# A change to a kernel

A Trainium2 kernel in raw Bass for eight cores. Each change is traced through the code before it is run; then its result is given, and at the end why.

## The inputs

From the reference program:

~~~python
kernel_name = 'mk_xattn_ffn_d4_seqx_r8_1b7636'
~~~

The reference program's inputs, by name, type and shape, before any split over the cores:

~~~text
x: float32 [8, 128, 128]
ctx_1024: float32 [8, 128, 128]
L0_xattn_in_proj_w: float32 [384, 128]
L0_xattn_in_proj_b: float32 [384]
L0_xattn_out_w: float32 [128, 128]
L0_xattn_out_b: float32 [128]
L0_ffn_ln_gamma: float32 [128]
L0_ffn_ln_beta: float32 [128]
L0_ffn_abel_w: float32 [128, 128]
L0_ffn_abel_b: float32 [128]
L0_ffn_moe_gate_w: float32 [128, 8]
L0_ffn_moe_gate_b: float32 [8]
L0_ffn_ew1: float32 [8, 128, 256]
L0_ffn_eb1: float32 [8, 256]
L0_ffn_ew2: float32 [8, 256, 128]
L0_ffn_eb2: float32 [8, 128]
L0_ffn_gens: float32 [3, 128, 128]
L0_ffn_gc_w: float32 [256, 1]
L0_ffn_gc_b: float32 [1]
L1_xattn_Wq: float32 [128, 128]
L1_xattn_bq: float32 [128]
L1_xattn_Wk: float32 [128, 128]
L1_xattn_bk: float32 [128]
L1_xattn_Wv: float32 [128, 128]
L1_xattn_bv: float32 [128]
L1_xattn_Wo: float32 [128, 128]
L1_xattn_bo: float32 [128]
L1_xattn_w1: float32 [64, 3]
L1_xattn_b1: float32 [64]
L1_xattn_w2: float32 [64, 64]
L1_xattn_b2: float32 [64]
L1_xattn_w3: float32 [1, 64]
L1_xattn_b3: float32 [1]
L1_ffn_w1: float32 [8, 512, 128]
L1_ffn_w2: float32 [8, 128, 256]
L1_ffn_router_w: float32 [8, 128]
L2_xattn_Wq: float32 [128, 128]
L2_xattn_Wk: float32 [128, 128]
L2_xattn_Wv: float32 [128, 128]
L2_xattn_Wo: float32 [128, 128]
L2_ffn_w_gate: float32 [512, 128]
L2_ffn_w_up: float32 [512, 128]
L2_ffn_w_down: float32 [128, 512]
L3_xattn_Wq: float32 [128, 512]
L3_xattn_Wkv: float32 [128, 1024]
L3_xattn_null_kv: float32 [2, 64]
L3_xattn_ln_q_g: float32 [512]
L3_xattn_ln_q_b: float32 [512]
L3_xattn_ln_out_g: float32 [512]
L3_xattn_ln_out_b: float32 [512]
L3_xattn_Wout: float32 [512, 128]
L3_ffn_gate_w: float32 [128, 8]
L3_ffn_gate_b: float32 [8]
L3_ffn_w1: float32 [8, 128, 512]
L3_ffn_b1: float32 [8, 512]
L3_ffn_w2: float32 [8, 512, 128]
L3_ffn_b2: float32 [8, 128]
~~~

## The kernel

This version passes the check below. Parts that the changes do not touch are left out, as marked.

~~~python
import concourse.bass as bass
from concourse import mybir
from contextlib import ExitStack
CORES = 8
T, D = 128, 128
NH, HD = 16, 8
GR, HG = 4, 4
E = 8
EPS = 1e-5
NEG = -1.0e30
LOG_T_MIN, LOG_T_MAX = -2.302585092994046, 2.302585092994046
LN2 = 0.6931471805599453
# ... lines 13 to 17 left out
ROOT = 177.0 ** 0.5
X3 = 2.0 / 3.0
X1, X2 = X3 * (1 + ROOT) / 88, X3 * (1 + ROOT) / 352
X4, X5 = (-271 + 29 * ROOT) / (315 * X3), 11 * (-1 + ROOT) / (1260 * X3)
X6, X7 = 11 * (-9 + ROOT) / (5040 * X3), (89 - ROOT) / (5040 * X3 ** 2)
Y2 = (857 - 58 * ROOT) / 630
CONST_COLS = dict(ident=128, iota8=8, mask4=4, ind16=16, causal_q=128, causal_k=128)
PARAM_COLS = dict(
    l0_wq=128, l0_wk=128, l0_wv=128, l0_bq=1, l0_bk=1, l0_bv=1,
# ... lines 27 to 32 left out
LOADS = [("l0_wq", "l0_bv"), ("l0_wo", "gc_b"), ("l1_wq", "l1_gate"), ("l2_wq", "null_v"), ("l2_wg", "l2_wd"),
# ... lines 34 to 43 left out
CONST_AT, CONST_N = places(CONST_COLS)
PARAM_AT, PARAM_N = places(PARAM_COLS)
ROW_AT, ROW_N = places(ROW_COLS)
def build(nc, x_in, ctx_in, gens_in, consts_in, params_in, rows_in, moe0_in, moe1_in, moe2_in, out):
# ... lines 48 to 52 left out
    with ctx:
# ... lines 54 to 58 left out
        ctxT = sb("ctxT", [D, T])
        consts = sb("consts", [128, CONST_N])
        params = sb("params", [128, PARAM_N])
        rows = sb("rows", [1, ROW_N])
        moe0 = sb("moe0", [128, E * sum(MOE_W[0])])
        moe1 = sb("moe1", [128, E * sum(MOE_W[1])])
        moe2 = sb("moe2", [128, E // 2 * sum(MOE_W[2])])
        assert E * sum(MOE_W[0]) == E // 2 * sum(MOE_W[2])
        def experts_of(tile, m):
            return tile[:].rearrange("p (e n) -> p e n", n=sum(MOE_W[m]))
# ... lines 69 to 73 left out
        gen, gen2, lift, mid, high, scaled, pw = [early[:, k].rearrange("p (a g n) -> p a g n", a=2, g=3) for k in range(7)]
        pws = [pw, lift]
        late = early[:].rearrange("p k n -> p (k n)")
        def const(name):
            at, n = CONST_AT[name]
            return consts[:, at:at + n]
        def par(name, lo=0, n=None):
            at, width = PARAM_AT[name]
            return params[:, at + lo:at + (width if n is None else lo + n)]
        def row(name, lo=0, n=None):
            at, width = ROW_AT[name]
            return rows[:, at + lo:at + (width if n is None else lo + n)]
# ... lines 86 to 98 left out
        kT = sb("kT", [D, 3, T])
        V = sb("V", [T, 3, D])
        Km = sb("Km", [D, HG * T])
# ... lines 102 to 105 left out
        def head_columns(half, first):
            at = half * 8 * 128 + first
# ... lines 108 to 167 left out
        o3T = blocks(Km[:])
# ... lines 169 to 175 left out
        bank = [ctx.enter_context(nc.psum_tensor(f"bank{i}", [128, 512], fp32)) for i in range(8)]
        xnT_at, q_at, oT_at, lg_at = slice(0, 128), slice(128, 256), slice(256, 384), slice(384, 384 + E)
        x_loaded, ctx_loaded, consts_loaded, masks_loaded, gens_loaded, rows_loaded, stored = [sem(n) for n in (
            "x_loaded", "ctx_loaded", "consts_loaded", "masks_loaded", "gens_loaded", "rows_loaded", "stored")]
        params_loaded = [sem(f"params_loaded{i}") for i in range(len(LOADS))]
# ... lines 181 to 186 left out
        kv_ps, k_ready, km_ready, v_ready = [sem(n) for n in ("kv_ps", "k_ready", "km_ready", "v_ready")]
# ... lines 188 to 193 left out
        gen_ps, gen2_ready, lift_ready, mid_ready, pw_ready, sq_ps, sq_ready = [sem(n) for n in (
            "gen_ps", "gen2_ready", "lift_ready", "mid_ready", "pw_ready", "sq_ps", "sq_ready")]
        turn_ready = sem("turn_ready")
        high_summed, low_summed = sem("high_summed"), sem("low_summed")
# ... lines 198 to 213 left out
        kT3_ps, kmax_ready, ekT_ready, ek_ps, ek_ready, v3_ps, v3_ready, ctx_ps, bd_ready, null_ready, null_made = [
            sem(n) for n in ("kT3_ps", "kmax_ready", "ekT_ready", "ek_ps", "ek_ready", "v3_ps", "v3_ready", "ctx_ps",
                             "bd_ready", "null_ready", "null_made")]
        lno_ps, lno_ready, q3_ps, qs_ready, qe_ready, qeT_ps, qeT_ready, o3_ps, o3_ready, o3T_ps, o3T_ready, y3_ps = [sem(n) for n in (
            "lno_ps", "lno_ready", "q3_ps", "qs_ready", "qe_ready", "qeT_ps", "qeT_ready", "o3_ps", "o3_ready", "o3T_ps", "o3T_ready", "y3_ps")]
        block = ctx.enter_context(nc.Block())
        HALVES = [slice(0, INNER // 2), slice(INNER // 2, INNER)]
        HEAD_HALVES = [slice(0, LH // 2), slice(LH // 2, LH)]
# ... lines 222 to 227 stand in the diff
        TURN = {0: 1, 1: 2, 2: 3, 3: 4, 4: 5, 6: 6, 7: 7}
        CHUNKS = [w2 // 128 for _, w2, _ in MOE_W]
        S_BANKS = [[0, 1, 2, 5], [0, 1, 2, 3], [0, 1, 2, 3]]
        UP_RING = [[0, 1], [0, 1, 5, 3], [0, 1, 2, 3]]
        DOWN_BANKS = [[2, 3, 2, 3, 2, 3, 2, 7], [6, 7, 2], [6, 7]]
        up_at = lambda m, e: bank[UP_RING[m][e % len(UP_RING[m])]]
        down_at = lambda m, e: bank[DOWN_BANKS[m][e % len(DOWN_BANKS[m])]][:, 0:D]
        AV_BANKS = [[2, 5], [5, 3], [1, 2]]
# ... lines 236 to 244 left out
        def _(sp):
            def load_params(n):
                first, last = LOADS[n]
                lo, hi = PARAM_AT[first][0], sum(PARAM_AT[last])
                sp.dma_start(params[:, lo:hi], params_in[:, lo:hi]).then_inc(params_loaded[n], 16)
            def load_experts(m):
                for i in range(E // EXPERTS_PER_LOAD):
                    e = slice(EXPERTS_PER_LOAD * i, EXPERTS_PER_LOAD * (i + 1))
                    place, to = experts_of([moe0, moe1, moe2][m], m), e
                    if m == 2 and i >= E // EXPERTS_PER_LOAD // 2:
                        sp.wait_ge(down_ps[0], E)
# ... lines 256 to 265 stand in the diff
            load_params(2)
            load_params(3)
            load_experts(0)
            sp.dma_start(consts[:, masks:CONST_N], consts_in[:, masks:CONST_N]).then_inc(masks_loaded, 16)
            load_experts(1)
            load_params(4)
            load_params(5)
            load_experts(2)
            sp.wait_ge(x_ready, 8)
            sp.dma_start(out, x[:]).then_inc(stored, 16)
            sp.wait_ge(stored, 16)
        @block.gpsimd
        def _(pool):
            steps = [0]
            def link(ins):
                steps[0] += 1
                ins.then_inc(pchain, 1)
                pool.wait_ge(pchain, steps[0])
# ... lines 284 to 294 left out
            for half in range(2):
                nc.gpsimd.memset(head_columns(half, 64 * (1 - half)), 1.0).then_inc(vz_made, 1)
            def value_columns(K):
                pool.wait_ge(v_ready, K + 1)
                if K:
                    pool.wait_ge(av_done, 2 * K)
                for half in range(2):
                    last = nc.gpsimd.tensor_copy(head_columns(half, 64 * half),
# ... lines 303 to 309 stand in the diff
                return nc.gpsimd.tensor_tensor(dst.rearrange("p (s t) -> p s t", s=HG), src.unsqueeze(1).broadcast_to([D, HG, T]),
                                               const("mask4").unsqueeze(2).broadcast_to([D, HG, T]), ALU.mult)
            def weight_quant(k):
                w = par(("l2_wg", "l2_wu", "l2_wd")[k])
                link(nc.gpsimd.tensor_scalar(wr[:, 0], w, wsc[:, 1, k:k + 1], MAGIC, ALU.mult, ALU.add))
                link(nc.gpsimd.tensor_scalar(wr[:, 1], wr[:, 0], MAGIC, 1.0, ALU.subtract, ALU.min))
                nc.gpsimd.tensor_scalar(wq[:, k, :], wr[:, 1], -1.0, None, ALU.max).then_inc(wq_ready, 1)
                pool.wait_ge(wq_ready, k + 1)
            pool.wait_ge(neghalf_made, 1)
            deviation(0)
            pool.wait_ge(consts_loaded, 16)
            pool.wait_ge(gens_loaded, 16)
            link(nc.gpsimd.tensor_scalar(flat(scaled), flat(gen), X5 / X4 * SCALED, 0.0, ALU.mult, ALU.add))
            link(nc.gpsimd.tensor_tensor(flat(high), flat(scaled), idt6, ALU.add))
# ... lines 324 to 332 stand in the diff
            pool.wait_ge(params_loaded[1], 16)
            nc.gpsimd.tensor_scalar(gammac[:], par("ln_gamma"), (1.0 + EPS) ** -0.5, None, ALU.mult).then_inc(gamma_made, 1)
            deviation(1)
            pool.wait_ge(mv_ready, 1)
            pool.wait_ge(x_ready, 1)
            link(nc.gpsimd.tensor_tensor(rstd[:, 8:9], veps[:, 8:9], neghalf[:], ALU.pow))
            link(nc.gpsimd.tensor_scalar(xres[:, 0], x[:], mv[:, 1, 0:1], rstd[:, 8:9], ALU.subtract, ALU.mult))
# ... lines 340 to 346 left out
            nc.gpsimd.tensor_copy(causq[:], const("causal_q"))
# ... lines 348 to 353 left out
            nc.gpsimd.tensor_tensor(nullpart, km[:, 3].unsqueeze(2).broadcast_to([128, BLOCKS, LD]),
                                    par("null_v").unsqueeze(1).broadcast_to([128, BLOCKS, LD]), ALU.mult).then_inc(null_made, 1)
# ... lines 356 to 365 left out
            pool.wait_ge(params_loaded[5], 16)
            nc.gpsimd.tensor_tensor(gwo, par("l3_wo").rearrange("p (j d) -> p j d", j=BLOCKS),
                                    par("lno_g").unsqueeze(2).broadcast_to([128, BLOCKS, D]), ALU.mult).then_inc(gwo_made, 1)
# ... lines 369 to 372 left out
        def _(act):
            copy = lambda dst, src: nc.scalar.activation(dst, src, ACT.Copy)
            def norm_turned(n):
                act.wait_ge(xnT_ps, TURN[n])
                src = bank[4][:, xnT_at]
                if n in (3, 7):
                    copy(rstd_row[:], src).then_inc(centred_ready, 1)
                else:
# ... lines 381 to 406 stand in the diff
                    copy(rstd_row[:], bank[RSTD_BANKS[2 * K]][:, 0:T]).then_inc(rstd_row_ready, 1)
                else:
                    act.wait_ge(q_ps, 1)
                if K == 1:
                    keys_values(2, 3)
                    act.wait_ge(q_scaled, 1)
                    nc.scalar.activation(qT[:, 0], qscaled[:], ACT.Identity, bias=par("l1_bq"),
                                         accum_out=qsum[:]).then_inc(q_ready, 1)
                    linear_keys()
                    for r in range(GR):
                        act.wait_ge(nms_ready, r + 1)
                        for h in range(HG * r, HG * (r + 1)):
                            if h == NH - 2:
                                last.then_inc(stat_half, 1)
                            last = nc.scalar.activation(Ein[:, T * h:T * (h + 1)],
                                                        bank[S_BANKS[1][r]][:, T * (h % HG):T * (h % HG + 1)],
                                                        ACT.Exp, scale=HG_SCALE, bias=nms[:, h:h + 1],
# ... lines 424 to 426 left out
                    for k in range(2):
                        act.wait_ge(mlp_ps, k + 1)
                        nc.scalar.activation(tmlp[:, k, :], bank[4][0:64, NH * k:NH * (k + 1)], ACT.Gelu,
                                             bias=par(f"t_b{k + 1}")[0:64]).then_inc(mlp_ready, 1)
# ... lines 431 to 434 left out
                    nc.scalar.activation(tinv[:], logt[:], ACT.Exp, scale=-1.0, bias=negln2[:]).then_inc(tinv_ready, 1)
                    act.wait_ge(tinv_ready, 1)
                    for h in range(HG):
                        nc.scalar.activation(Ex[:, T * h:T * (h + 1)], bank[ST_BANKS[1][0]][:, T * h:T * (h + 1)], ACT.Exp,
                                             scale=tinv[:, h:h + 1]).then_inc(head_exp_ready, 1)
                    for r in range(1, GR):
                        cols = slice(HG * T * r, HG * T * (r + 1))
                        act.wait_ge(ein_ready, r)
                        last = nc.scalar.activation(Ex[:, cols], Ein[:, cols], ACT.Exp)
# ... lines 444 to 450 stand in the diff
                            copy(gen2[:, a], bank[6 + a][:, 0:384].rearrange("p (g n) -> p g n", g=3)).then_inc(gen2_ready, 1)
                    for r in range(GR):
                        act.wait_ge(st_ps, GR * K + r + 1)
                        if K and r == 0:
                            act.wait_ge(av_done, 2 * K)
                        nc.scalar.activation(Ex[:, HG * T * r:HG * T * (r + 1)], bank[ST_BANKS[K][r]][:], ACT.Exp,
                                             scale=HG_SCALE).then_inc(exp_ready, 1)
# ... lines 458 to 462 left out
            def linear_keys():
                act.wait_ge(kmax_ready, 3)
                for j in range(BLOCKS):
                    nc.scalar.activation(EkT[:, j], bank[6][:, T * j:T * (j + 1)], ACT.Exp, bias=km[:, 1, j:j + 1],
                                         accum_out=km[:, 2, j:j + 1])
                nc.scalar.activation(km[:, 3], km[:, 0], ACT.Exp).then_inc(ekT_ready, 1)
            def experts(m):
                if m:
                    norm_turned([1, 3, 7][m])
                def router():
                    act.wait_ge(gap_ready, m + 1)
                    if m == 1:
                        nc.scalar.activation(pr[:], lg[:, 1], ACT.Exp, bias=sm[:, 1, 0:1],
# ... lines 476 to 482 left out
                for e in range(E):
# ... lines 484 to 494 left out
                    else:
                        bias_at = sum(MOE_W[m][:2])
                        for c in range(CHUNKS[m]):
                            last = nc.scalar.activation(hs[:, e % RING, 128 * c:128 * (c + 1)], src[:, 128 * c:128 * (c + 1)],
                                                        ACT.Gelu, bias=expert(m, e)[:, bias_at + c:bias_at + c + 1])
# ... lines 500 to 506 left out
                    if m == 1 and 2 <= e < 5:
                        act.wait_ge(params_loaded[4], 16)
                        nc.scalar.activation([qs, qe, o3][e - 2], par(("l2_wg", "l2_wu", "l2_wd")[e - 2]), ACT.Abs,
# ... lines 510 to 523 left out
            def linear_attention():
                norm_turned(6)
                act.wait_ge(lno_ps, 1)
                copy(lno, bank[6][:, 0:256].rearrange("p (k n) -> p k n", k=2)).then_inc(lno_ready, 1)
                for i, c in enumerate(HALVES):
                    act.wait_ge(qs_ready, i + 1)
                    nc.scalar.activation(qe[:, c], qs[:, c], ACT.Exp).then_inc(qe_ready, 1)
                for i, c in enumerate(HALVES):
                    act.wait_ge(qeT_ps, i + 1)
                    copy(qeT.rearrange("p j t -> p (j t)")[:, c], bank[QET_BANKS[i]][:, c]).then_inc(qeT_ready, 1)
                for i, c in enumerate(HALVES):
# ... lines 535 to 540 stand in the diff
            squared_half(0, 0)
            squared_half(0, 1).then_inc(sq_ready, 1)
            experts(0)
            act.wait_ge(v3_ps, 1)
            copy(V3, bank[7][:]).then_inc(v3_ready, 1)
            attention(1)
            experts(1)
            attention(2)
# ... lines 549 to 552 left out
        def _(dve):
            steps = [0]
            def link(ins):
                steps[0] += 1
                ins.then_inc(dchain, 1)
                dve.wait_ge(dchain, steps[0])
# ... lines 559 to 562 left out
            mask = const("mask4").unsqueeze(2).broadcast_to([128, HG, T])
            def layer_norm(n):
                src = out_of(n // 2) if n in (1, 3, 5) else x[:]
                link(nc.vector.bn_stats(bn[:], src))
                link(nc.vector.bn_aggr(mv[:, n], bn[:]))
                if n == 6:
                    nc.vector.tensor_scalar(xn[:, n], x[:], mv[:, n, 0:1], None, ALU.subtract).then_inc(xn_ready, 1)
                    link(nc.vector.tensor_scalar(ve3[:, 2:3], mv[:, n, 1:2], EPS, EPS, ALU.add, ALU.mult))
                    return
                shift = EPS ** 2 / (1.0 + EPS) if n == 1 else EPS
                nc.vector.tensor_scalar(veps[:, n:n + 1], mv[:, n, 1:2], shift, None, ALU.add).then_inc(veps_ready, 1)
# ... lines 574 to 580 stand in the diff
                        residual(1)
                    if n in (3, 7):
                        dve.wait_ge(rstd_ps, RSTD_ROWS[n])
                        dve.wait_ge(centred_ready, 1 if n == 3 else 2)
                        nc.vector.tensor_tensor(xnT[:, n], rstd_row[:], bank[RSTD_BANKS[n]][:, 0:T],
                                                ALU.mult).then_inc(xnT_ready, 1)
                    return
                dve.wait_ge(rstd_ready, n + 1 if n < 6 else n)
                nc.vector.tensor_scalar(xn[:, n], src, mv[:, n, 0:1], rstd[:, n:n + 1], ALU.subtract,
                                        ALU.mult).then_inc(xn_ready, 1)
            def series_fourth():
                dve.wait_ge(gens_loaded, 16)
                dve.wait_ge(gen2_ready, 2)
                nc.vector.scalar_tensor_tensor(flat(lift), flat(gen), X1 / (X2 * SCALED), flat(gen2), ALU.mult,
# ... lines 595 to 607 stand in the diff
                nc.vector.scalar_tensor_tensor(pw[:, a], bank[6 + a][:, 0:384].rearrange("p (g n) -> p g n", g=3), X4 * FOURTH,
                                               pw[:, a], ALU.mult, ALU.add).then_inc(pw_ready, 1)
            def squared(k, a=0):
                power = pws[(k + 1) % 2]
                if k < SQUARINGS - 1:
                    dve.wait_ge(sq_ps, 2 * k + a + 1)
                    last = nc.vector.tensor_copy(power[:, a], bank[6 + a][:, 0:384].rearrange("p (g n) -> p g n", g=3))
                    if a == 0:
# ... lines 616 to 622 left out
            def rotation_step(k):
                dve.wait_ge(sq_ps, 2 * SQUARINGS + k)
                nc.vector.tensor_copy([rot23, rot][k][:, 0:D], bank[6][:, 0:128]).then_inc(sq_ready, 1)
                if k == 1:
                    dve.wait_ge(sq_ready, SQUARINGS + 2)
                    nc.vector.scalar_tensor_tensor(gjunk[:, 1], rot[:, 0:D], 1.0, par("gc_m"), ALU.mult, ALU.mult,
                                                   accum_out=rot[:, D:D + 1]).then_inc(sq_ready, 1)
            def attention(K):
                layer_norm(2 * K)
                if K == 0:
                    dve.wait_ge(consts_loaded, 16)
# ... lines 634 to 650 left out
                else:
                    for r in range(GR):
                        dve.wait_ge(s_ps, GR * K + r + 1)
                        nc.vector.tensor_reduce(negmb[:, K, HG * r:HG * (r + 1)],
                                                bank[S_BANKS[K][r]][:].rearrange("p (s t) -> p s t", s=HG), AX.X, ALU.max,
                                                negate=True).then_inc(max_ready, 1)
                if K == 0:
                    series_fourth()
                for half in range(2):
                    dve.wait_ge(av_done, 2 * K + half + 1)
                    mine, other = slice(64 * half, 64 * half + 64), slice(64 - 64 * half, 128 - 64 * half)
                    link(nc.vector.reciprocal(rinv[mine], av_at(K, half)[other]))
                    last = nc.vector.tensor_tensor(oT[mine, K], av_at(K, half)[mine], rinv[mine], ALU.mult)
                    if K == 0 and half == 0:
# ... lines 665 to 671 stand in the diff
                nc.vector.tensor_copy(x[:], out_of(K)).then_inc(x_ready, 1)
            def link_x(ins):
                sums[0] += 1
                ins.then_inc(x_ready, 1)
                dve.wait_ge(x_ready, sums[0])
# ... lines 677 to 685 stand in the diff
                    for h in range(first, end):
                        e = Ein[:, T * h:T * (h + 1)]
                        last = nc.vector.scalar_tensor_tensor(Ex[:, T * h:T * (h + 1)], e, 1.0, e, ALU.mult, ALU.mult,
# ... lines 689 to 695 stand in the diff
                    link(nc.vector.tensor_reduce(negF[:, heads], scores.rearrange("p (s t) -> p s t", t=T), AX.X, ALU.max,
                                                 negate=True))
                    return nc.vector.tensor_scalar(nms[:, heads], negF[:, heads], HG_SCALE, None, ALU.mult)
                def maxima(r):
                    dve.wait_ge(s_ps, GR + r + 1)
                    maxima_of(slice(HG * r, HG * (r + 1)), bank[S_BANKS[1][r]][:]).then_inc(nms_ready, 1)
                maxima(0)
                maxima(1)
                maxima(2)
                squares(0, HG)
                maxima(3)
                squares(HG, 2 * HG)
                squares(2 * HG, 3 * HG)
                nc.vector.tensor_copy(negmb[:, 1], negF[:]).then_inc(max_ready, GR)
                nc.vector.tensor_scalar(F[:, 1], negF[:], -HG_SCALE / T, None, ALU.mult)
                squares(NH - HG, NH - 2)
# ... lines 712 to 727 left out
                for r in range(1, GR):
                    dve.wait_ge(st_ps, GR + r + 1)
                    nc.vector.tensor_tensor(Ein[:, HG * T * r:HG * T * (r + 1)].rearrange("p (s t) -> p s t", s=HG),
                                            bank[ST_BANKS[1][r]][:].rearrange("p (s t) -> p s t", s=HG),
                                            tinv[:, HG * r:HG * (r + 1)].unsqueeze(2).broadcast_to([128, HG, T]),
                                            ALU.mult).then_inc(ein_ready, 1)
                linear_context()
            def linear_key_maxima():
                dve.wait_ge(kT3_ps, 1)
                dve.wait_ge(params_loaded[3], 16)
                nc.vector.tensor_reduce(km[:, 0], bank[6][:].rearrange("p (j t) -> p j t", j=BLOCKS), AX.X,
                                        ALU.max).then_inc(kmax_ready, 1)
            def linear_key_shift():
                dve.wait_ge(kmax_ready, 1)
                link(nc.vector.tensor_tensor(km[:, 0], km[:, 0], par("null_k"), ALU.max))
                nc.vector.tensor_scalar(km[:, 1], km[:, 0], -1.0, None, ALU.mult).then_inc(kmax_ready, 1)
                dve.wait_ge(kmax_ready, 2)
                nc.vector.tensor_tensor(km[:, 0], par("null_k"), km[:, 1], ALU.add).then_inc(kmax_ready, 1)
# ... lines 746 to 750 left out
            def linear_context():
# ... lines 752 to 756 left out
                    last = nc.vector.tensor_tensor(Bs[rr], bank[6][rr].rearrange("p (j e) -> p j e", j=BLOCKS)[:, :, rr],
                                                   nullpart[rr], ALU.add)
                link(last)
                for s in range(2):
                    rr = slice(64 * s, 64 * s + 64)
                    last = nc.vector.tensor_tensor(Bd[rr, :, rr], Bs[rr],
                                                   km[rr, 4].unsqueeze(2).broadcast_to([64, BLOCKS, LD]), ALU.mult)
                last.then_inc(bd_ready, 1)
# ... lines 765 to 770 stand in the diff
                                            ALU.add).then_inc(xnT_ready, 1)
                gate_scores(m)
                lag = LAG[1]
                if m == 1:
                    for t in range(2):
                        gated_first(t)
                        gated(t)
                    top_softmax(1, lambda: gated_first(2), lambda: gated(2))
# ... lines 779 to 781 left out
                if m == 0:
                    dve.wait_ge(abel_ready, 1)
                    link(nc.vector.scalar_tensor_tensor(gjunk[:, 0], abel[:, 0], 1.0, par("gc_a"), ALU.mult, ALU.mult,
                                                        accum_out=gz[:, 0:1]))
                    nc.vector.tensor_scalar(gz[:, 1:2], gz[:, 0:1], par("gc_b"), 0.5, ALU.add, ALU.mult).then_inc(gz_ready, 1)
                for t in range(E + (lag if m == 1 else 0)):
# ... lines 788 to 792 left out
                    if e >= 0:
# ... lines 794 to 804 left out
                        elif e == 0 and m != 1:
                            nc.vector.tensor_scalar(into, down_at(m, e), w, None, ALU.mult).then_inc(acc_done[m], 1)
                        elif e < (LATE if m == 0 else E) - 1:
                            nc.vector.scalar_tensor_tensor(into, down_at(m, e), w, x[:] if e == 0 else before, ALU.mult,
                                                           ALU.add).then_inc(acc_done[m], 1)
                        elif m == 0:
# ... lines 811 to 817 left out
                    elif m == 0 and e < 2 * SQUARINGS - 3:
# ... lines 819 to 848 left out
            def gate_scores(m):
# ... lines 850 to 855 left out
                else:
                    link(nc.vector.tensor_tensor(lg[:, m], src, par("l0_gate_b" if m == 0 else "l3_gate_b"), ALU.add))
                    link(nc.vector.max(mx[:, m], lg[:, m]))
                    nc.vector.tensor_tensor(s[:, 0:1], mx[:, m, 1:2], mx[:, m, 0:1], ALU.subtract).then_inc(gap_ready, 1)
            def top_softmax(m, first, second):
# ... lines 861 to 863 left out
                first()
# ... lines 865 to 869 left out
            def gate_weights(m, first=None, second=None):
                s = sm[:, m]
                found = signal(nc.vector.max_index(ix[:, m], mx[:, m], lg[:, m]))
                if first:
                    first()
# ... lines 875 to 932 left out
            def linear_attention():
                layer_norm(6)
                dve.wait_ge(params_loaded[5], 16)
# ... lines 936 to 942 left out
                for i, c in enumerate(HALVES):
                    last = nc.vector.scalar_tensor_tensor(qg[:, 0, c], bank[i][:, c], mv3[:, 0, 0:1], par("lnq_g")[:, c],
# ... lines 945 to 947 left out
                normed = [signal(nc.vector.scalar_tensor_tensor(qg[:, 1, c], qg[:, 0, c], rs3[:, 0:1], par("lnq_b")[:, c], ALU.mult,
# ... lines 949 to 953 left out
                for i, h in enumerate(HEAD_HALVES):
                    dve.wait_ge(dchain, topped[i])
                    nc.vector.tensor_tensor(heads(qs)[:, h], heads(qg[:, 1])[:, h],
                                            qh[:, 0, h].unsqueeze(2).broadcast_to([T, LH // 2, LD]),
# ... lines 958 to 961 left out
                for i, h in enumerate(HEAD_HALVES):
                    dve.wait_ge(o3_ps, i + 1)
                    nc.vector.tensor_tensor(heads(o3)[:, h], heads(bank[O3_BANKS[i]][:])[:, h],
                                            qh[:, 2, h].unsqueeze(2).broadcast_to([T, LH // 2, LD]), ALU.mult).then_inc(o3_ready, 1)
# ... lines 966 to 978 left out
            dve.wait_ge(params_loaded[1], 16)
# ... lines 980 to 987 left out
        def _(pe):
            mm = nc.tensor.matmul
            def keys_values(K, ps):
                wk, wv = par(f"l{K}_wk"), par(f"l{K}_wv")
                if K == 0:
                    pe.wait_ge(ctx_loaded, 16)
                    pe.wait_ge(params_loaded[0], 16)
                mm(bank[ps][:, 0:128], wk, ctxT[:], start=True, stop=True)
                mm(bank[ps][:, 128:256], ctxT[:], wv, start=True, stop=True).then_inc(kv_ps, 1)
            def turn_norm(n):
                pe.wait_ge(xn_ready, n + 1)
                nc.tensor.transpose(bank[4][:, xnT_at], xn[:, n], ident).then_inc(xnT_ps, 1)
            def scale_row(n):
                pe.wait_ge(rstd_ready, n + 1 if n < 6 else n)
                mm(bank[RSTD_BANKS[n]][:, 0:T], rstd[:, n:n + 1].broadcast_to([T, D]), ident, start=True,
                   stop=True).then_inc(rstd_ps, 1)
            def attention(K):
# ... lines 1005 to 1010 stand in the diff
                    scale_row(2 * K)
                pe.wait_ge(xnT_ready, TURN[2 * K])
                mm(bank[4][:, q_at], par(f"l{K}_wq"), xnT[:, 2 * K], start=True, stop=True).then_inc(q_ps, 1)
                if K == 1:
                    keep_clock(4, 5)
                if K == 0:
                    pe.wait_ge(gens_loaded, 16)
                    product_half(gen, gen, 6, 0).then_inc(gen_ps, 1)
# ... lines 1019 to 1021 left out
                def scores(r):
                    rr = slice(32 * r, 32 * r + 32)
                    dst = bank[S_BANKS[K][r]]
                    mm(dst[:], qT[rr, K // 2], Km[rr], start=K < 2, stop=True).then_inc(s_ps, 1)
                def scores_turned(*groups):
                    for s in range(HG):
                        cols = slice(T * s, T * (s + 1))
                        for r in groups:
                            rr = slice(32 * r, 32 * r + 32)
                            mm(bank[ST_BANKS[K][r]][:, cols], Km[rr, cols], qT[rr, K // 2], start=K < 2 and s == 0,
                               stop=True, skip_group_check=True)
                def less_maxima(r):
                    pe.wait_ge(max_ready, g + r + 1)
                    dst = bank[ST_BANKS[K][r]]
                    for s in range(HG):
                        h = HG * r + s
                        last = mm(dst[:, T * s:T * (s + 1)], negmb[:, K, h:h + 1].broadcast_to([T, T]), identb[:],
                                  start=False, stop=True, skip_group_check=True)
                    last.then_inc(st_ps, 1)
                def values(r):
# ... lines 1042 to 1045 left out
                    for h in range(HG * r, HG * (r + 1)):
# ... lines 1047 to 1054 left out
                pe.wait_ge(km_ready, K + 1)
                if K == 1:
# ... lines 1057 to 1068 left out
                    keep_clock(2, 5)
                    pe.wait_ge(feat_ready, 1)
                    for a in range(3):
                        last = mm(bank[4][0:64, 0:NH], par("t_w1", 64 * a, 64), F[:, a], start=a == 0, stop=a == 2)
                    last.then_inc(mlp_ps, 1)
                    pe.wait_ge(mlp_ready, 1)
                    mm(bank[4][0:64, NH:2 * NH], par("t_w2")[0:64], tmlp[:, 0], start=True, stop=True).then_inc(mlp_ps, 1)
                    keep_clock(1, 5)
                    mm(bank[5][:, 0:NH], ones[0:1], par("t_b3")[0:1].broadcast_to([1, NH]), start=True, stop=False)
                    pe.wait_ge(mlp_ready, 2)
                    mm(bank[5][:, 0:NH], par("t_w3")[0:64], tmlp[:, 1], start=False, stop=True).then_inc(mlp_ps, 1)
# ... lines 1080 to 1085 left out
                    keep_clock(2, 3)
                    for r in range(GR):
                        values(r)
                elif K == 0:
# ... lines 1090 to 1094 left out
                    for k in range(3):
                        last = nc.tensor.transpose(bank[7][:, 128 * k:128 * (k + 1)], gen2[:, 0, k, :], ident)
                    last.then_inc(gen_ps, 1)
# ... lines 1098 to 1106 left out
                    product(gen2, lift, 6).then_inc(gen_ps, 1)
# ... lines 1108 to 1120 left out
                    values(2)
                    values(3)
                if K < 2:
                    pe.wait_ge(rows_loaded, 16)
                    pe.wait_ge(params_loaded[1], 16)
                    mm(out_of(K), par(f"l{K}_bv").broadcast_to([D, T]), par(f"l{K}_wo"), start=True, stop=False)
                    mm(out_of(K), ones[0:1, 0:T], row(f"l{K}_bo"), start=False, stop=False)
                pe.wait_ge(x_loaded, 16) if K == 0 else pe.wait_ge(x_ready, 2 * K)
# ... lines 1129 to 1138 stand in the diff
                mm(bank[ST_BANKS[2][r]][:], identb[:], causk[:].unsqueeze(1).broadcast_to([128, HG, T]), start=True, stop=True)
            def keep_clock(n, ps=7):
                for _ in range(n):
                    mm(bank[ps][:, 0:128], ones[:], ones[:], start=True, stop=True)
            def linear_keys():
                pe.wait_ge(params_loaded[3], 16)
                for j in range(BLOCKS):
                    last = mm(bank[6][:, T * j:T * (j + 1)], par("l3_wk", 128 * j, 128), ctxT[:], start=True, stop=True)
                last.then_inc(kT3_ps, 1)
            def linear_values():
                pe.wait_ge(params_loaded[3], 16)
                mm(bank[7][:], ctxT[:], par("l3_wv"), start=True, stop=True).then_inc(v3_ps, 1)
            def product_half(left, right, ps, a):
                for k in range(3):
                    last = mm(bank[ps + a][:, 128 * k:128 * k + 128], left[:, 1 - a, k, :], right[:, a, k, :], start=True,
                              stop=True)
                return last
            def product(left, right, ps):
                product_half(left, right, ps, 0)
                return product_half(left, right, ps, 1)
            def squaring(k, halves=(0,)):
                power = pws[k % 2]
                if k:
                    pe.wait_ge(sq_ready, k)
                else:
                    pe.wait_ge(pw_ready, 2)
                if k < SQUARINGS - 1:
                    for a in halves:
                        product_half(power, power, 6, a).then_inc(sq_ps, 1)
                else:
                    for a, i in ((1, 0), (1, 1), (0, 2)):
                        last = mm(bank[6 + a][:, 128 * i:128 * i + 128], power[:, 1 - a, i, :], power[:, a, i, :], start=True,
                                  stop=True)
                    last.then_inc(sq_ps, 1)
# ... lines 1173 to 1177 left out
            def rotation_step(k):
                pe.wait_ge(sq_ready, SQUARINGS + k)
                mm(bank[6][:, 0:128], pw[:, 1, 1 - k, :], pw[:, 0, 2, :] if k == 0 else rot23[:], start=True,
                   stop=True).then_inc(sq_ps, 1)
            def experts(m):
                n = [1, 3, 7][m]
                turn_norm(n)
                if m:
# ... lines 1186 to 1192 stand in the diff
                    mm(bank[4][:, lg_at], xnT[:, n], par(["l0_gate", "l1_gate", "l3_gate"][m]), start=True,
                       stop=True).then_inc(lg_ps, 1)
                if m == 0:
# ... lines 1196 to 1201 stand in the diff
                        pe.wait_ge(moe_loaded[m][e // EXPERTS_PER_LOAD], 16)
                    if e >= ring:
                        pe.wait_ge(h_ready[m], e - ring + 1)
                    for c in range(w1 // 128):
                        cols = slice(128 * c, 128 * (c + 1))
                        last = mm(up_at(m, e)[:, cols], expert(m, e)[:, cols], xnT[:, n], start=True, stop=True)
                    last.then_inc(up_ps[m], 1)
                def down(e):
# ... lines 1210 to 1222 left out
                def router_turned():
                    pe.wait_ge(wgt_ready, m + 1)
                    if m == 0:
                        pe.wait_ge(abel_ready, 1)
                        for i in range(2):
                            mm(bank[4][:, T * i:T * (i + 1)], wgt[:, 0, LATE + i:LATE + i + 1].broadcast_to([T, D]), ident,
                               start=True, stop=True)
                    nc.tensor.transpose(bank[4][0:E, oT_at], wgt[:, m], ident).then_inc(wT_ps, 1)
                def second_biases():
                    pe.wait_ge(wT_ready, 1 if m == 0 else 2)
                    mm(bank[5][:, 0:D], wT[:], par("l0_b2" if m == 0 else "l3_b2")[0:E], start=True, stop=True).then_inc(bias_ps, 1)
                lag = LAG[m]
                for t in range(E + lag):
# ... lines 1236 to 1245 left out
                    if m == 0 and t < 2 * SQUARINGS - 3:
                        (turned if t % 2 else squaring)((t + 2) // 2 if t % 2 == 0 else (t + 1) // 2)
                    elif m == 0 and t < 2 * SQUARINGS - 1:
# ... lines 1249 to 1261 left out
            def bit_ffn():
                pe.wait_ge(xq_ready, 1)
                nc.tensor.transpose(bank[4][:].bitcast(bf16)[:, 0:T], xq[:], identb[:]).then_inc(xqT_ps, 1)
                keep_clock(1)
# ... lines 1266 to 1269 left out
                keep_clock(14)
# ... lines 1271 to 1275 left out
                keep_clock(2)
# ... lines 1277 to 1282 left out
            def linear_attention():
                turn_norm(6)
                keep_clock(2)
                pe.wait_ge(params_loaded[5], 16)
                pe.wait_ge(xnT_ready, TURN[6])
                for i, c in enumerate(HALVES):
                    mm(bank[i][:, c], xnT[:, 6], par("l3_wq")[:, c], start=True, stop=True).then_inc(q3_ps, 1)
                pe.wait_ge(gwo_made, 1)
                for j in range(BLOCKS):
                    mm(bank[6][:, 0:128], par("lno_b", j, 1).broadcast_to([128, T]), par("l3_wo", 128 * j, 128),
# ... lines 1293 to 1296 left out
                keep_clock(9)
# ... lines 1298 to 1303 left out
                keep_clock(1)
# ... lines 1305 to 1310 left out
                keep_clock(1)
                for j in range(BLOCKS):
                    cols = slice(128 * j, 128 * (j + 1))
                    pe.wait_ge(o3_ready, j // 2 + 1)
                    turned = nc.tensor.transpose(bank[O3T_BANKS[j // 2]][:, cols], o3[:, cols], ident)
                    if j % 2:
                        turned.then_inc(o3T_ps, 1)
                keep_clock(1)
                for j in range(BLOCKS):
                    pe.wait_ge(o3T_ready, j // 2 + 1)
# ... lines 1321 to 1332 stand in the diff
            keys_values(2, 3)
            attention(1)
            keep_clock(5)
            experts(1)
            pe.wait_ge(caus_made, 1)
            for r in (0, 1, 3):
                causal(r)
# ... lines 1340 to 1345 left out
            keep_clock(10)
            bit_ffn()
            keep_clock(6)
            linear_attention()
            keep_clock(7)
            experts(2)
def kernel(**inputs):
# ... lines 1353 to 1361 left out
    def wide(v, k=128):
        return np.broadcast_to(np.reshape(v, (1, -1)), (k, v.size))
# ... lines 1364 to 1372 left out
    p["l0_bq"], p["l0_bk"], p["l0_bv"] = col(b[0:D]), col(b[D:2 * D]), col(b[2 * D:])
# ... lines 1374 to 1383 left out
    p["t_w3"] = pad(np.broadcast_to(g["L1_xattn_w3"].T, (64, 128)))
# ... lines 1385 to 1395 left out
    params = np.concatenate([p[name] for name in PARAM_COLS], axis=1)
# ... lines 1397 to 1400 left out
    c = dict(ident=np.eye(128), iota8=np.broadcast_to(np.arange(8), (128, 8)),
             mask4=(part[:, None] // HD % HG == np.arange(HG)), ind16=(part[:, None] // HD == np.arange(NH)),
             causal_q=np.where(part[None, :] > part[:, None], NEG, 0.0),
             causal_k=np.where(part[:, None] > part[None, :], NEG, 0.0))
    consts = np.concatenate([c[name].astype(np.float32) for name in CONST_COLS], axis=1)
    def first(w1):
# ... lines 1407 to 1413 left out
    shared = dict(
        gens_in=np.stack([gens, gens.transpose(0, 2, 1)]).transpose(2, 0, 1, 3),
        consts_in=consts, params_in=params, rows_in=rows,
        moe0_in=np.concatenate([first(g["L0_ffn_ew1"]), second(g["L0_ffn_ew2"]), first_bias(g["L0_ffn_eb1"])], axis=2),
        moe1_in=np.concatenate([first(g["L1_ffn_w1"].transpose(0, 2, 1)), second(g["L1_ffn_w2"].transpose(0, 2, 1))], axis=2),
        moe2_in=np.concatenate([first(g["L3_ffn_w1"]), second(g["L3_ffn_w2"]), first_bias(g["L3_ffn_b1"])], axis=2))
    shared = {k: np.ascontiguousarray(a) for k, a in shared.items()}
    in_maps = [dict(x_in=np.ascontiguousarray(g["x"][i]), ctx_in=np.ascontiguousarray(g["ctx_1024"][i].T), **shared)
# ... lines 1422 to 1428 left out
~~~

## The check

Each version is built for the chip and then run in the instruction-level simulator with its race detector on. The run must end, and the outputs must be finite and agree with the reference within bounds. A version can fail by a data race, a semaphore race, a deadlock, NaN or inf, wrong values, a read of memory that it has not written, or a refusal by the build. The simulator fills memory that was never written with NaN and refuses most reads of bytes that still belong to an earlier tile.

## Change 1, to the kernel above

~~~diff
--- before.py
+++ after.py
@@ -222,6 +222,7 @@
         QET_BANKS, O3_BANKS, O3T_BANKS = [1, 0], [2, 4], [3, 1]
         SCALED = 2.0 ** -SQUARINGS
         FOURTH = X2 * SCALED ** 4
+        masks = CONST_AT["causal_q"][0]
         idt6 = ident.unsqueeze(1).broadcast_to([128, 6, 128])
         def flat(a):
             return a.rearrange("p a g n -> p (a g) n")
@@ -256,10 +257,6 @@
                         place, to = experts_of(moe0, 2), slice(e.start - E // 2, e.stop - E // 2)
                     sp.dma_start(place[:, to, :], moe_in[m][:, e, :]).then_inc(moe_loaded[m][i], 16)
             sp.dma_start(x[:], x_in).then_inc(x_loaded, 16)
-            masks = CONST_AT["causal_q"][0]
-            sp.dma_start(ctxT[:], ctx_in).then_inc(ctx_loaded, 16)
-            load_params(0)
-            sp.dma_start(consts[:, 0:masks], consts_in[:, 0:masks]).then_inc(consts_loaded, 16)
             sp.dma_start(gen, gens_in).then_inc(gens_loaded, 16)
             sp.dma_start(rows[:], rows_in).then_inc(rows_loaded, 16)
             load_params(1)
@@ -303,7 +300,7 @@
                                                  V[:, K, 64 * half:64 * half + 64].rearrange("p (h d) -> p h d", d=HD))
                 last.then_inc(vz_ready, 1)
             def head_keys(K):
-                pool.wait_ge(k_ready, K + 1)
+                pool.wait_ge(k_ready, K)
                 pool.wait_ge(st_ps, GR * K)
                 in_group(Km[:], kT[:, K]).then_inc(km_ready, 1)
             def in_group(dst, src):
@@ -324,9 +321,9 @@
             value_columns(0)
             pool.wait_ge(gen2_ready, 2)
             link(nc.gpsimd.tensor_scalar(flat(scaled), flat(gen2), X6 / X4 * SCALED ** 2, 0.0, ALU.mult, ALU.add))
-            link(nc.gpsimd.tensor_tensor(flat(high), flat(scaled), flat(high), ALU.add))
-            nc.gpsimd.tensor_scalar(flat(scaled), flat(gen), SCALED, 0.0, ALU.mult, ALU.add).then_inc(high_summed, 1)
+            nc.gpsimd.tensor_tensor(flat(high), flat(scaled), flat(high), ALU.add).then_inc(high_summed, 1)
             pool.wait_ge(high_summed, 1)
+            link(nc.gpsimd.tensor_scalar(flat(scaled), flat(gen), SCALED, 0.0, ALU.mult, ALU.add))
             link(nc.gpsimd.tensor_tensor(flat(pw), flat(scaled), idt6, ALU.add))
             link(nc.gpsimd.tensor_scalar(flat(scaled), flat(gen2), Y2 * SCALED ** 2, 0.0, ALU.mult, ALU.add))
             nc.gpsimd.tensor_tensor(flat(pw), flat(scaled), flat(pw), ALU.add).then_inc(low_summed, 1)
@@ -381,26 +378,19 @@
                     copy(xnT[:, n], src).then_inc(xnT_ready, 1)
             def keys_values(K, ps):
                 act.wait_ge(kv_ps, K + 1)
-                if K == 0:
-                    act.wait_ge(params_loaded[0], 16)
                 if K == 1:
                     act.wait_ge(params_loaded[2], 16)
                 if K == 2:
                     copy(kT[:, K], bank[ps][:, 0:128]).then_inc(k_ready, 1)
-                elif K == 1:
+                else:
                     nc.scalar.activation(kT[:, K], bank[ps][:, 0:128], ACT.Identity, bias=par(f"l{K}_bk"),
                                          accum_out=ksum[:]).then_inc(k_ready, 1)
-                else:
-                    nc.scalar.activation(kT[:, K], bank[ps][:, 0:128], ACT.Identity, bias=par(f"l{K}_bk")).then_inc(k_ready, 1)
-                if K:
-                    values_copied(K, ps)
+                values_copied(K, ps)
             def values_copied(K, ps):
                 copy(V[:, K], bank[ps][:, 128:256]).then_inc(v_ready, 1)
             def attention(K):
                 if K != 1:
                     norm_turned(2 * K)
-                if K == 0:
-                    keys_values(0, 3)
                 src = bank[4][:, q_at]
                 if K:
                     act.wait_ge(rstd_ps, RSTD_ROWS[2 * K])
@@ -444,7 +434,9 @@
                         last.then_inc(exp_ready, 2 if r == 1 else 1)
                 else:
                     if K == 0:
+                        act.wait_ge(params_loaded[0], 16)
                         nc.scalar.activation(qT[:, 0], src, ACT.Identity, bias=par("l0_bq")).then_inc(q_ready, 1)
+                        act.wait_ge(km_ready, 1)
                         values_copied(0, 3)
                         for a in range(2):
                             act.wait_ge(gen_ps, a + 1)
@@ -535,6 +527,11 @@
                     act.wait_ge(o3T_ps, i + 1)
                     copy(o3T.rearrange("p j t -> p (j t)")[:, c], bank[O3T_BANKS[i]][:, c]).then_inc(o3T_ready, 1)
                 act.preload_act_table(ACT.Gelu)
+            first, last = LOADS[0]
+            lo, hi = PARAM_AT[first][0], sum(PARAM_AT[last])
+            act.dma_start(consts[:, 0:masks], consts_in[:, 0:masks]).then_inc(consts_loaded, 16)
+            act.dma_start(ctxT[:], ctx_in).then_inc(ctx_loaded, 16)
+            act.dma_start(params[:, lo:hi], params_in[:, lo:hi]).then_inc(params_loaded[0], 16)
             act.preload_act_table(ACT.Exp)
             attention(0)
             keys_values(1, 2)
@@ -574,7 +571,7 @@
                 if n == 1:
                     nc.vector.tensor_scalar(veps[:, 8:9], mv[:, 1, 1:2], EPS, None, ALU.add).then_inc(mv_ready, 1)
                     residual(0)
-                    series_sum(1)
+                    series_sum(0)
                 if n in (2, 3, 4, 5, 7):
                     nc.vector.tensor_scalar(xn[:, n], src, mv[:, n, 0:1], None, ALU.subtract).then_inc(xn_ready, 1)
                     if n == 3:
@@ -595,13 +592,17 @@
                                                ALU.add).then_inc(lift_ready, 1)
             def halves(ps):
                 return [(a, bank[ps + a][:, 0:384].rearrange("p (g n) -> p g n", g=3)) for a in range(2)]
+            def series_mid(a):
+                nc.vector.scalar_tensor_tensor(mid[:, a], gen2[:, a], X3 * SCALED ** 2 / FOURTH, halves(6)[a][1], ALU.mult, ALU.add)
+            def series_high(a):
+                nc.vector.scalar_tensor_tensor(high[:, a], halves(6)[a][1], X7 / X4 * FOURTH, high[:, a], ALU.mult,
+                                               ALU.add).then_inc(mid_ready, 1)
             def series_eighth():
                 dve.wait_ge(gen_ps, 3)
                 dve.wait_ge(high_summed, 1)
-                for a, fourth in halves(6):
-                    nc.vector.scalar_tensor_tensor(mid[:, a], gen2[:, a], X3 * SCALED ** 2 / FOURTH, fourth, ALU.mult, ALU.add)
-                    last = nc.vector.scalar_tensor_tensor(high[:, a], fourth, X7 / X4 * FOURTH, high[:, a], ALU.mult, ALU.add)
-                last.then_inc(mid_ready, 1)
+                series_mid(1)
+                series_high(0)
+                series_mid(0)
             def series_sum(a):
                 dve.wait_ge(gen_ps, 4 + a)
                 dve.wait_ge(low_summed, 1)
@@ -665,7 +666,7 @@
                         series_eighth()
                 last.then_inc(oT_ready, 1)
                 if K == 0:
-                    series_sum(0)
+                    series_high(1)
                 dve.wait_ge(out_ps, K + 1)
             def residual(K):
                 sums[0] += 1
@@ -677,9 +678,10 @@
             sums = [0]
             def masked_keys():
                 dve.wait_ge(params_loaded[0], 16)
-                dve.wait_ge(k_ready, 1)
-                nc.vector.tensor_tensor(Km[:].rearrange("p (s t) -> p s t", s=HG), kT[:, 0].unsqueeze(1).broadcast_to([D, HG, T]),
-                                        mask, ALU.mult).then_inc(km_ready, 1)
+                dve.wait_ge(kv_ps, 1)
+                nc.vector.scalar_tensor_tensor(Km[:].rearrange("p (s t) -> p s t", s=HG),
+                                               bank[3][:, 0:128].unsqueeze(1).broadcast_to([D, HG, T]), par("l0_bk"), mask,
+                                               ALU.add, ALU.mult).then_inc(km_ready, 1)
             def statistics():
                 def squares(first, end):
                     dve.wait_ge(stat_half, 1) if end == NH - 2 else dve.wait_ge(stat_ready, (end - 1) // HG + 1)
@@ -689,7 +691,7 @@
                                                               accum_out=zsum[:, 1, h:h + 1])
                     return last
                 dve.wait_ge(q_ready, 2)
-                dve.wait_ge(k_ready, 2)
+                dve.wait_ge(k_ready, 1)
                 link(nc.vector.tensor_scalar(F[:, 0], const("ind16"), qsum[:], ksum[:], ALU.mult, ALU.mult))
                 nc.vector.tensor_scalar(F[:, 0], F[:, 0], HG_SCALE / (T * T), None, ALU.mult)
                 def maxima_of(heads, scores):
@@ -765,6 +767,7 @@
             def experts(m):
                 layer_norm([1, 3, 7][m])
                 if m == 0:
+                    series_sum(1)
                     dve.wait_ge(xnT_ps, TURN[1])
                     dve.wait_ge(gamma_made, 1)
                     nc.vector.tensor_scalar(xnT[:, 1], bank[4][:, xnT_at], gammac[:], par("ln_beta"), ALU.mult,
@@ -1005,6 +1008,7 @@
                 g = GR * K
                 turn_norm(2 * K)
                 if K == 0:
+                    keep_clock(3)
                     keys_values(0, 3)
                 else:
                     keep_clock(1, 5)
@@ -1129,10 +1133,12 @@
                 mm(out_of(K), ident, x[:], start=K == 2, stop=False)
                 if K == 0:
                     pe.wait_ge(mid_ready, 1)
-                    for a in range(2):
-                        product_half(mid, high, 6, a).then_inc(gen_ps, 1)
+                    product_half(mid, high, 6, 0).then_inc(gen_ps, 1)
                 pe.wait_ge(oT_ready, K + 1)
                 mm(out_of(K), oT[:, K], par(f"l{K}_wo"), start=False, stop=True).then_inc(out_ps, 1)
+                if K == 0:
+                    pe.wait_ge(mid_ready, 2)
+                    product_half(mid, high, 6, 1).then_inc(gen_ps, 1)
             def causal(r):
                 mm(bank[S_BANKS[2][r]][:], identb[:], causq[:].unsqueeze(1).broadcast_to([128, HG, T]), start=True, stop=False)
             def causal_turned(r):
@@ -1186,7 +1192,7 @@
                     scale_row(n)
                     keep_clock(1)
                 else:
-                    squaring(0, (1,))
+                    squaring(0)
                 pe.wait_ge(xnT_ready, TURN[n])
                 w1 = MOE_W[m][0]
                 def router():
@@ -1196,6 +1202,7 @@
                     router()
                     mm(bank[5][:, 0:128], ones[0:1, 0:T], row("abel_b"), start=True, stop=False)
                     mm(bank[5][:, 0:128], xnT[:, n], par("abel_w"), start=False, stop=True).then_inc(abel_ps, 1)
+                    squaring(0, (1,))
                 def up(e):
                     ring = len(UP_RING[m])
                     if e % EXPERTS_PER_LOAD == 0:
@@ -1321,12 +1328,11 @@
                     last = mm(bank[5][:, 0:128], o3T[:, j], gwo[:, j], start=j == 0, stop=j == BLOCKS - 1)
                 last.then_inc(y3_ps, 1)
             pe.wait_ge(ones_made, 1)
-            keep_clock(17)
+            keep_clock(10)
             pe.wait_ge(consts_loaded, 16)
             attention(0)
             pe.wait_ge(params_loaded[2], 16)
             keys_values(1, 2)
-            squaring(0)
             experts(0)
             linear_keys()
             linear_values()
~~~

### Trace

1. The diff, hunk by hunk.
 - `masks` moves up to the build scope.
 - SP loses its loads of ctxT, params group 0 and the front of consts.
 - Pool `head_keys(K)` waits `k_ready` K instead of K+1. In the series code, `high_summed` moves from the `scaled` write to the `high` write.
 - ACT `keys_values` drops the K=0 case, and its K=0 call goes. `values_copied(0, 3)` is now preceded by `km_ready` 1, and the bq bias by `params_loaded[0]`. ACT issues the three DMAs at its start.
 - DVE `layer_norm(1)` calls `series_sum(0)`, and `series_sum(1)` moves to `experts(0)`. `series_eighth` is split into mid(1), high(0), mid(0), with high(1) after `oT_ready`. `masked_keys` reads bank 3 directly. `statistics` waits `k_ready` 1.
 - PE adds `keep_clock(3)` on bank 7. The mid×high product is split: half 0 into bank 6 before the output matmul, half 1 into bank 7 after it. `squaring(0)` moves into `experts(0)`, its second half after abel. The warm-up goes from 17 to 10.

2. Loads. ACT runs `act.dma_start(consts[:, 0:masks], ...)`, with `masks` bound in the enclosing scope before the block functions. ACT may issue plain DMAs through hardware descriptor generation. SP still uses `masks` for `consts[:, masks:CONST_N]`, and that column range is disjoint. Each semaphore keeps one DMA with one increment of 16. The three loads precede `attention(0)` on ACT and wait on nothing, so no cycle forms here.

3. `k_ready` count. The only increments left come from `keys_values(1, 2)`, giving 1, and `keys_values(2, 3)`, giving 2. Pool `head_keys(1)` waits 1 and `head_keys(2)` waits 2. `statistics` waits 1, and that increment comes with the accumulation into `ksum`. The counts agree.

4. Bank 3 at K=0. PE writes columns 0:128 and 128:256 and then increments `kv_ps`. DVE waits `kv_ps` 1 and reads bank 3 in `masked_keys`. Could ACT read the same bank at that time, a collision? ACT has `act.wait_ge(km_ready, 1)` before `values_copied(0, 3)`, and `km_ready` is raised by that DVE instruction. Pool's `head_keys(1)` cannot supply the first count, since it waits `st_ps` 4, which needs the K=0 scores. Removing ACT's K=0 `keys_values` took its `kv_ps` wait away, but `km_ready` 1 implies `kv_ps` 1.

5. Operands of the new `masked_keys`. One tensor input is in PSUM, the other is `mask` in SBUF, and the scalar `par("l0_bk")` is [128, 1]. Only one tensor input comes from PSUM, so it is legal. `params_loaded[0]` is waited on in the same function. The call site and its consts wait are partly left out; `attention(0)` on DVE shows a `consts_loaded` wait.

6. ACT's bias `par("l0_bq")` is covered by the new `act.wait_ge(params_loaded[0], 16)`.

7. Pool's series. `high` is written with `high_summed`, Pool waits for it, then overwrites `scaled` under `link`, and the next read of `scaled` comes after the link wait. The input read of `scaled` by the `high` instruction finished before the rewrite. DVE waits `high_summed` 1 before touching `high`, now the exact producer. Nothing is open.

8. `series_eighth`. DVE waits `gen_ps` 3, the product `product(gen2, lift, 6)`, which lies in bank 6 (a=0) and bank 7 (a=1). The instructions are then:
 - mid(1): reads bank 7, writes `mid[:, 1]`.
 - high(0): reads bank 6, writes `high[:, 0]`, increments `mid_ready` to 1.
 - mid(0): reads `halves(6)[0][1]`, which is bank 6 columns 0:384, and writes `mid[:, 0]`. It carries no increment.

9. The consumer on PE is `pe.wait_ge(mid_ready, 1)` followed by `product_half(mid, high, 6, 0)`. That uses `left[:, 1 - a]` = `mid[:, 1]` and `right[:, a]` = `high[:, 0]`, and writes `bank[6 + 0]` columns 0:384. The inputs are ready at `mid_ready` 1: high(0) is the signal and mid(1) precedes it on the DVE's strict FIFO. The output is another matter: the same bank 6 columns are still to be read by mid(0), which comes after the increment.

10. Does another wait order mid(0) before that write? Going back on PE from the product: `ident, x[:]` into `out_of(0)` after `x_loaded`, then the bias matmuls after `rows_loaded` and `params_loaded[1]`, then `values(2)`, `values(3)`. The DVE reaches `series_eighth` inside the `half == 0` trip. The next DVE signal known to follow mid(0) is `last.then_inc(oT_ready, 1)` after half 1, and PE waits `oT_ready` only after the product. A DVE signal issued before `series_eighth` cannot cover mid(0). So nothing that PE has waited on implies that mid(0) has read bank 6.

11. The removed form had the single increment on the last high, after all four reads of banks 6 and 7, so it covered both. The new form signals one bank 6 read too early. When PE has already parked at the wait, its matmul starts while mid(0) reads the same bank in all quadrants. The Trainium skill's PSUM page says a TensorE write against a VectorE read on one bank and quadrant raises a collision. The values could also be taken after overwrite.

12. Half 1: PE waits `mid_ready` 2, raised by high(1), the last reader of bank 7 here. mid(0), which half 1 reads, precedes it in DVE order. This one closes.

13. Series sums. `gen_ps` 4 is half 0 and `gen_ps` 5 is half 1. `series_sum(0)` waits 4, and `series_sum(1)` waits 5 in `experts(0)`. PE's half 1 needs only `mid_ready` 2, raised before DVE waits `out_ps`. `squaring(0)` waits `pw_ready` 2, raised by `series_sum(1)`, whose waits are already met by PE work ahead of it. PE's `turn_norm(1)` needs `xn_ready`, which DVE issues before. No deadlock appears, and the bank 6/7 reads end before squaring writes.

14. `keep_clock(3)` writes bank 7 before any series product on the same in-order PE queue. The shorter warm-up only alters timing.

15. Weighing. The load moves, `k_ready` renumbering and bank 3 handover hold. The unordered pair is DVE mid(0) reading bank 6 against PE's half 0 product writing bank 6 after `mid_ready` 1. It is missing on every schedule, so the race detector should report it before any wrong value is compared. The forecast is a data race.

Verdict before the run: it fails with a data race (chance of passing: 4 in 100).

### Result

The version failed with a data race.

~~~text
PsumBankConflict: PSUM bank conflict (core 0): PE WRITE(bank6) and the earlier DVE READ(bank6) both use PSUM bank 6, partitions 0-31, and nothing orders them: the earlier instruction is DVE instruction #16 and engine PE is only synchronized with DVE instructions through #15.
Prior Instruction I-468 : DVE TensorScalarPtr out=[dt.float32@early_set+2304:[[5376, 128], [1, 384]]] in=[dt.float32@early_set+768:[[5376, 128], [1, 384]], 6299.716964172836, dt.float32@bank6_set:[[512, 128], [1, 384]]] op0=AluOpType.mult reverse0=False op1=AluOpType.add reverse1=False apply_transpose=False is_tensor_scalar_addr=False is_scalar_tensor_tensor=True is_tensor_tensor_scan=False negate_second_output=False 
Current Instruction I-1069 :  PE Matmult wait:S[mid_ready]>=1 out=[dt.float32@bank6_set:[[512, 128], [1, 128]]] in=[dt.float32@early_set+3072:[[5376, 128], [1, 128]], dt.float32@early_set+2688:[[5376, 128], [1, 128]]] start_tensor_calc=True stop_tensor_calc=True tile_size=(128, 128) tile_position=(0, 0) 
~~~

## Trying a fix

Steps 9 to 11 found this fault. DVE instruction #16 (I-468) is `series_mid(0)` reading bank 6; `mid_ready` 1 covers DVE only through #15, `series_high(0)`; I-1069 is the half 0 product. The signalling read of bank 6 must come last, so the two calls swap.

~~~diff
--- before.py
+++ after.py
@@ -602,6 +602,6 @@
                 dve.wait_ge(high_summed, 1)
                 series_mid(1)
+                series_mid(0)
                 series_high(0)
-                series_mid(0)
             def series_sum(a):
                 dve.wait_ge(gen_ps, 4 + a)
~~~

With `series_high(0)` last, `mid_ready` 1 follows both reads of bank 6 and the write of `mid[:, 1]`. The totals stay 1 and 2, and `series_high(1)` still guards bank 7 before half 1. No new wait appears and the increment moves behind no wait, so no new deadlock can. The remaining risk is a second fault in the moved `squaring(0)`, the loads or the bank 3 handover, where some consumers are left out; the printed waits there agree. Chance of passing: 88 in 100.

The patched version passed the check.

The run confirms that the swap closes the bank 6 conflict and that no second fault shows in the simulator; the patched version was not run on a chip. It is a cure: `mid_ready` 1 now follows all three instructions of `series_eighth`. It gives up releasing the half 0 product ahead of `series_mid(0)`. The split product and the late `series_high(1)` stay. The moved loads and `squaring(0)` passed only together with the rest.

## Why change 1 failed

The deciding rule is that accesses of two engines to one PSUM bank and quadrant must be ordered, even where the matmul's own operands are ready. It stands in the Trainium skill's PSUM page and in the message. Before the change, one increment on the last `high` write followed all four reads of banks 6 and 7, and PE waited for it before either half.

On a chip. By that page a chip is exposed too: overlap raises `PSUM_COLLISION` and the reader mostly gets wrong data. Whether the two overlap in time on a chip is not run.

The trace in hindsight. The forecast was right, and by the real cause. Steps 8 to 10 decided it.

Step 10 has one false phrase, "The next DVE signal known to follow mid(0)" is `oT_ready`. In the half 1 trip `link(nc.vector.reciprocal(...))` raises `dchain` earlier. No printed PE line waits on `dchain`, so the finding stands. Step 13 is loose where it says that the waits of `series_sum(1)` are met by PE work: `gen_ps` 5 is PE's, but `low_summed` is raised by Pool, and `series_sum(0)` has already waited for it. Its finding of no deadlock does not change.

Step 12 holds: count 2 follows the last bank 7 read that must come before the half 1 product, and the patched version keeps that arrangement. Its pass also settles steps 3, 4 and 13 for the simulator: the `k_ready` counts, the bank 3 handover and the absence of deadlock. Step 5 rested in part on left-out lines around the call to `masked_keys`.

To carry over. When a product is split and its semaphore is raised earlier, check that this wait, or another one that PE has passed, orders two things before the released matmul: every access another engine still has to make to the data that was in its PSUM bank and quadrants, and the writes of its operands.
